# A change to a kernel

A Trainium2 kernel in raw Bass for eight cores. Each change is traced through the code before it is run; then its result is given, and at the end why.

## The inputs

From the reference program:

~~~python
kernel_name = 'mk_seq_postln_d1_jaxref_1024_7b060e'
def setup_inputs(seed: int = 0):
    np.random.seed(seed)
    _w = jnp.asarray
    def _L0_attn_setup():
        import jax, jax.numpy as jnp
        import numpy as np
        import math
        B, S, E, H = (2, 2048, 1024, 16)
        D = E // H
        WINDOW = 512
        EPS = 1e-05
        def _layernorm(x, gamma, beta):
            mu = jnp.mean(x, axis=-1, keepdims=True)
            var = jnp.var(x, axis=-1, keepdims=True)
            return (x - mu) * jax.lax.rsqrt(var + EPS) * gamma + beta
        key = jax.random.key(seed)
        ks = jax.random.split(key, 5)
        return {'x': jax.random.normal(ks[0], (B, S, E), jnp.float32), 'W_qkv': jax.random.normal(ks[1], (E, 3 * E), jnp.float32) * E ** (-0.5), 'b_qkv': jax.random.normal(ks[2], (3 * E,), jnp.float32) * 0.02, 'q_gamma': jnp.ones((D,), jnp.float32), 'q_beta': jnp.zeros((D,), jnp.float32), 'k_gamma': jnp.ones((D,), jnp.float32), 'k_beta': jnp.zeros((D,), jnp.float32), 'W_out': jax.random.normal(ks[3], (E, E), jnp.float32) * E ** (-0.5), 'b_out': jax.random.normal(ks[4], (E,), jnp.float32) * 0.02}
    _L0_attn_in = _L0_attn_setup()
    def _L0_ffn_setup():
        import jax, jax.numpy as jnp
        import numpy as np
        EPS_RMS = 1e-06
        EPS_ACT = 1e-05
        def simple_rms_norm(x):
            ms = jnp.mean(jnp.square(x), axis=-1, keepdims=True)
            return x * jax.lax.rsqrt(ms + EPS_RMS)
        def activation_quant(x):
            absmax = jnp.max(jnp.abs(jax.lax.stop_gradient(x)), axis=-1, keepdims=True)
            scale = 127.0 / jnp.clip(absmax, EPS_ACT, None)
            q = jnp.clip(jnp.round(x * scale), -128.0, 127.0) / scale
            return x + jax.lax.stop_gradient(q - x)
        key = jax.random.key(seed)
        k1, k2, k3 = jax.random.split(key, 3)
        B, S, D_IN, D_OUT = (8, 8192, 1024, 1024)
        x = jax.random.normal(k1, (B, S, D_IN), dtype=jnp.float32)
        w_int8 = jax.random.randint(k2, (D_OUT, D_IN), -128, 128, dtype=jnp.int32)
        weight_scale = jnp.float32(127.0 / 0.06)
        bias = jax.random.normal(k3, (D_OUT,), dtype=jnp.float32) * 0.01
        return {'x': x, 'w_int8': w_int8, 'weight_scale': weight_scale, 'bias': bias}
    _L0_ffn_in = _L0_ffn_setup()
    _d = {
        "L0_attn_x": _L0_attn_in["x"],
        "L0_attn_W_qkv": _L0_attn_in["W_qkv"],
        "L0_attn_b_qkv": _L0_attn_in["b_qkv"],
        "L0_attn_q_gamma": _L0_attn_in["q_gamma"],
        "L0_attn_q_beta": _L0_attn_in["q_beta"],
        "L0_attn_k_gamma": _L0_attn_in["k_gamma"],
        "L0_attn_k_beta": _L0_attn_in["k_beta"],
        "L0_attn_W_out": _L0_attn_in["W_out"],
        "L0_attn_b_out": _L0_attn_in["b_out"],
        "L0_ffn_w_int8": _L0_ffn_in["w_int8"],
        "L0_ffn_weight_scale": _L0_ffn_in["weight_scale"],
        "L0_ffn_bias": _L0_ffn_in["bias"],
    }
    _x0 = _d["L0_attn_x"]
    _d["L0_attn_x"] = jax.random.normal(jax.random.fold_in(jax.random.key(seed), 1), (8, 2048, 1024), dtype=_x0.dtype)
    del _x0
    return _d
~~~

## The kernel

This version passes the check below. Parts that the changes do not touch are left out, as marked.

~~~python
import numpy as np
import ml_dtypes
import contextlib
import math
import concourse.bass as bass
import concourse.mybir as mybir
from concourse.bass_utils import run_bass_kernel_spmd
F32 = mybir.dt.float32
BF16 = mybir.dt.bfloat16
I32 = mybir.dt.int32
AF = mybir.ActivationFunctionType
ALU = mybir.AluOpType
AX = mybir.AxisListType
BF16NP = ml_dtypes.bfloat16
S = 2048
E = 1024
H = 16
D = 64
NT = S // 128
NG = NT // 4
NP = NG * 8
ALPHA = 0.5
MAGIC = 12582912.0
DEN = 2.0 ** -60
NKEY = 63
FIRST = -3
FOLD = 6
TAIL = NT - 4
U_R4 = ([(4, 0, 0, 4)], "diag0")
U_R3 = ([(3, 0, 0, 4)], "far3")
U_R20 = ([(2, 0, 0, 3), (0, 384, 0, 1)], "far23")
U_R57 = ([(5, 0, 1, 3), (7, 384, 3, 1)], "diag03")
U_R16 = ([(1, 0, 0, 2), (6, 256, 2, 2)], "far1diag2")
U_R6 = ([(6, 256, 2, 2)], "diag2")
def units(g):
    return [U_R4, U_R57, U_R6] if g == 0 else [U_R4, U_R3, U_R20, U_R57, U_R16]
def base(p):
    return 3 * p if p < 8 else 24 + 5 * (p - 8)
def pv_units(s, j):
    out = []
    if 0 <= s < NP:
        out += [(s, i) for i in {3: [0, 1], 4: [2]}.get(j, [])]
    if 8 <= s - 1 < NP:
        out += [(s - 1, i) for i in {0: [3], 1: [4]}.get(j, [])]
    return out
def proj_tile(s):
    g, c = s // 8 - 1, s % 8
    return 4 * g + c if c < 4 and 0 <= g < NG - 1 else None
def ffn_tile(s):
    t = proj_tile(s - 4)
    return t
def chunk(s):
    return s + 3 if 0 <= s + 3 < NP else None
def v_units(s):
    return [(v, v // 8, v % 4, v % 8 // 4)
            for v in {-3: [], -2: [0, 1], -1: [2, 3]}.get(s, [s + 4]) if v < NP]
def build_nc():
    nc = bass.Bass("TRN2", target_bir_lowering=False)
    def dram(n, shape, dt_=F32):
        return nc.dram_tensor(n, shape, dt_, kind="ExternalInput").ap()
    d_x = dram("x", [S, E])
    d_xT = dram("xT", [NG, 128, 8, 512])
    d_wqk = dram("wqk", [8, 128, 8, 256])
    d_wv = dram("wv", [128, 8, E])
    d_wo = dram("wo", [128, 8, E])
    d_w8 = dram("w8", [128, 8, E], I32)
    d_cv = dram("cv", [128, 32])
    d_bo = dram("bo", [128, E])
    d_fb = dram("fb", [128, E])
    d_cb = dram("cb", [128, 896], BF16)
    d_pc = dram("pc", [128, 128])
    d_out = nc.dram_tensor("out", [S, E], F32, kind="ExternalOutput").ap()
    st = contextlib.ExitStack()
    with st:
        def sb(n, s, dt_):
            return st.enter_context(nc.sbuf_tensor(n, s, dt_)).ap()
        def ps(n, s, dt_):
            return st.enter_context(nc.psum_tensor(n, s, dt_)).ap()
        def sem(n):
            return st.enter_context(nc.semaphore(n))
        wqk = sb("wqk_s", [128, 8 * 8 * 256], BF16).rearrange("p (c k n) -> p c k n", k=8, n=256)
        wv = sb("wv_s", [128, 8 * E], BF16).rearrange("p (k n) -> p k n", n=E)
        wo = sb("wo_s", [128, 8 * E], BF16).rearrange("p (k n) -> p k n", n=E)
        wf = sb("wf_s", [128, 8 * E], BF16).rearrange("p (k n) -> p k n", n=E)
        xT = [sb("xT%d" % i, [128, 8 * 512], BF16).rearrange("p (k n) -> p k n", n=512)
              for i in range(2)]
        kT = sb("kT", [128, 8 * 1024], BF16).rearrange("p (c n) -> p c n", n=1024)
        qa = [sb("qa%d" % i, [128, 8 * 512], BF16).rearrange("p (c n) -> p c n", n=512)
              for i in range(2)]
        vt = sb("vt", [128, 8 * 8 * 192], BF16).rearrange("p (t c n) -> p t c n", c=8, n=192)
        pT = [sb("pT%d" % i, [128, 1024], BF16) for i in range(4)]
        xh_all = sb("xh", [128, 4 * E], F32)
        xh = [xh_all[:, i * E:(i + 1) * E] for i in range(4)]
        wst = [xh_all[:, i * 2048:(i + 1) * 2048] for i in range(2)]
        q8 = [sb("q8_%d" % i, [128, E], BF16) for i in range(2)]
        q8T = [sb("q8T%d" % i, [128, E], BF16) for i in range(2)]
        zb = [sb("zb%s" % n, [128, 512], BF16) for n in "qk"]
        sq = [sb("sq%s" % n, [128, 512], BF16) for n in "qk"]
        lnv = sb("lnv", [128, 1024], F32)
        nrm = sb("nrm", [128, 512], BF16)
        q8s = sb("q8s", [128, 512], BF16)
        bd = sb("bd", [128, 512], BF16)
        crep = sb("crep", [128, 512], BF16)
# ... lines 104 to 184 left out
        def half(ap, h):
            return ap[:, h * 512:(h + 1) * 512]
        def both(ap, c0, c1):
            return ap.rearrange("p (h n) -> p h n", n=512)[:, :, c0:c1]
        def sync_program(e):
            e.dma_start(out=cv, in_=d_cv).then_inc(s_const, 16)
# ... lines 191 to 198 left out
            for t in range(NT):
                if t < 4:
                    e.wait_ge(s_cen, 8)
                    e.wait_ge(s_cen2, 8)
                else:
                    if t - 4 < TAIL - 1:
                        e.wait_ge(s_out, t - 3)
                    else:
                        e.wait_ge(s_out2, 1)
                    e.dma_start(out=d_out[(t - 4) * 128:(t - 3) * 128, :], in_=xh[t % 4]
# ... lines 209 to 212 left out
            for t in range(NT - 4, NT):
                if t < NT - 1:
                    e.wait_ge(s_out2, t - TAIL + 2)
                else:
                    e.wait_ge(s_out, TAIL)
                e.dma_start(out=d_out[t * 128:(t + 1) * 128, :], in_=xh[t % 4]
# ... lines 219 to 221 left out
        def tensor_program(e):
            free = {}
            def take(bank):
                if bank in free:
                    e.wait_ge(*free[bank])
# ... lines 227 to 239 left out
            def var(n, i):
                take("d1")
                e.wait_ge(s_sq, 2 * n + i + 1)
                e.matmul(d1, blk, sq[i], start=True, stop=True).then_inc(s_var, 1)
                free["d1"] = (s_lnv, 2 * n + i + 1)
            def guard(n):
                take("d1")
                e.wait_ge(s_q8s, n + 1)
                e.wait_ge(s_bd, n + 1)
                for i in range(4):
                    m = e.matmul(d1[:, i * 128:(i + 1) * 128], q8s[:, i * 128:(i + 1) * 128],
                                 bd[:, i * 128:(i + 1) * 128], start=True, stop=True)
                m.then_inc(s_gd, 1)
                free["d1"] = (s_cr, n + 1)
            def shift(n):
                take("d1")
                for i in range(4):
                    m = e.matmul(d1[:, i * 128:(i + 1) * 128], crep[:, i * 128:(i + 1) * 128],
                                 id32, start=True, stop=True)
                m.then_inc(s_C, 1)
                free["d1"] = (s_qp, n + 1)
            def v(u, g, i, hf):
                take("d0")
                if u % 8 == 0:
                    e.wait_ge(s_xT[g % 2], 16 * (g // 2 + 1))
                if u % 4 == 0 and g == 0:
                    e.wait_ge(s_wv[hf], 16)
                for k in range(8):
                    m = e.matmul(d0, xT[g % 2][:, k, i * 128:(i + 1) * 128], half(wv[:, k], hf),
                                 start=(k == 0), stop=(k == 7))
                m.then_inc(s_V, 1)
                free["d0"] = (s_vev, u + 1)
            def proj(t, hf):
                g, i = t // 4, t % 4
                take("d0")
                e.wait_ge(s_at, 8 * g + 8)
                for k in range(8):
                    m = e.matmul(d0, qa[g % 2][:, k, i * 128:(i + 1) * 128], half(wo[:, k], hf),
                                 start=(k == 0), stop=(k == 7))
                m.then_inc(s_proj, 1)
                free["d0"] = (s_h, 2 * t + hf + 1)
            def ffn(t, hf):
                take("d0")
                e.wait_ge(s_q8e, t + 1)
                if t == 0:
                    e.wait_ge(s_w8, 16)
                for k in range(8):
                    m = e.matmul(d0, q8T[t % 2][:, k * 128:(k + 1) * 128], half(wf[:, k], hf),
                                 start=(k == 0), stop=(k == 7))
                m.then_inc(s_ffn, 1)
                free["d0"] = (s_y, 2 * t + hf + 1)
            def q8_transposes(t):
                take("d1")
                e.wait_ge(s_q8, t + 1)
                for k in range(8):
                    m = e.transpose(d1b[:, k * 128:(k + 1) * 128],
                                    q8[t % 2][:, k * 128:(k + 1) * 128], ident)
                m.then_inc(s_q8T, 1)
                free["d1"] = (s_q8e, t + 1)
            def scores(p, u):
                g, c = p // 8, p % 8
                k = base(p) + u
                if u == 0:
                    e.wait_ge(s_qp, p + 1)
                if k >= 2:
                    e.wait_ge(s_exp, k - 1)
                for r, col, q0, nq in units(g)[u][0]:
                    slot = (4 * g - 4 + r) % 8
                    for h in range(2):
                        m = e.matmul(sc[k % 2][:, h * 512 + col:h * 512 + col + nq * 128],
                                     kT[64 * h:64 * h + 64, c, slot * 128:(slot + 1) * 128],
                                     qa[g % 2][64 * h:64 * h + 64, c, q0 * 128:(q0 + nq) * 128],
                                     start=True, stop=True)
                m.then_inc(s_S, 1)
            def pv(p, u):
                g, c = p // 8, p % 8
                k = base(p) + u
                if u == 0:
                    if p:
                        e.wait_ge(s_at, p)
                    e.wait_ge(s_vev, 8 * g + 4 * (c // 4) + 4)
                e.wait_ge(s_pm, k + 1)
                pieces = units(g)[u][0]
                last_u = len(units(g)) - 1
                for i, (r, col, q0, nq) in enumerate(pieces):
                    slot = (4 * g - 4 + r) % 8
                    for h in range(2):
                        m = e.matmul(ov[h][:, q0 * 128:(q0 + nq) * 128],
                                     vt[:, slot, c, 64 * h:64 * h + 128],
                                     pT[k % 4][:, h * 512 + col:h * 512 + col + nq * 128],
                                     start=(u == 0), stop=(u == last_u and i == len(pieces) - 1))
                m.then_inc(s_pv, 1)
            e.wait_ge(s_const, 48)
            e.matmul(d0[:, 0:16], pc, cv[:, 8:24], start=True, stop=True).then_inc(s_bmm, 1)
            free["d0"] = (s_pre, 2)
            for s in range(FIRST, NP):
                n = chunk(s)
                tp, tf = proj_tile(s), ffn_tile(s)
                tq = proj_tile(s - 3)
                for j in range(5):
                    if 0 <= s < NP and j < len(units(s // 8)):
                        scores(s, j)
                    if n is not None and j < 2:
                        z(n, j)
                    if j == 0 and FIRST + 2 <= s <= 8:
                        e.wait_ge(s_cr, s + 2)
                        shift(s + 1)
                    if j == 2:
                        for vu in v_units(s):
                            v(*vu)
                    if j >= 3 and tp is not None:
                        proj(tp, j - 3)
                    if j >= 3 and tf is not None:
                        ffn(tf, j - 3)
                    for p, u in pv_units(s, j):
                        pv(p, u)
                    if j == 0 and tq is not None:
                        q8_transposes(tq)
                    if n is not None and 1 <= j <= 2:
                        var(n, j - 1)
                    if j == 3 and chunk(s - 1) is not None:
                        guard(n - 1 if n is not None else NP - 1)
                    if j == 4 and s >= 8 and chunk(s - 1) is not None:
                        e.wait_ge(s_cr, chunk(s - 1) + 1)
                        shift(chunk(s - 1))
                    if s == FOLD and j >= 3:
                        take("d0")
                        e.wait_ge(s_wo, 16)
                        for k in range(8):
                            m = e.matmul(d0, bvr[:, k, :], half(wo[:, k], j - 3),
                                         start=(k == 0), stop=(k == 7))
                        m.then_inc(s_bmm, 1)
                        free["d0"] = (s_bo, j - 2)
            def proj_part(bank, t, hf, ks):
                for k in ks:
                    m = e.matmul(bank, qa[1][:, k, (t % 4) * 128:(t % 4 + 1) * 128],
                                 half(wo[:, k], hf), start=(k == 0), stop=(k == 7))
                if k == 7:
                    m.then_inc(s_proj, 1)
            def ffn_tail(t, bank):
                e.wait_ge(s_q8e2, t - TAIL + 1)
                for hf in range(2):
                    for k in range(8):
                        m = e.matmul(half(bank, hf), q8T[t % 2][:, k * 128:(k + 1) * 128],
                                     half(wf[:, k], hf), start=(k == 0), stop=(k == 7))
                    m.then_inc(s_ffn, 1)
            def transposes_tail(t, bank):
                e.wait_ge(s_q8, t + 1)
                for k in range(8):
                    m = e.transpose(bank.bitcast(BF16)[:, k * 128:(k + 1) * 128],
                                    q8[t % 2][:, k * 128:(k + 1) * 128], ident)
                m.then_inc(s_q8T, 1)
            take("d1")
            e.wait_ge(s_at, NP - 1)
            proj_part(d1, TAIL, 0, range(7))
            for p, u in pv_units(NP, 0) + pv_units(NP, 1):
                pv(p, u)
            take("d0")
            proj_part(d0, TAIL, 1, range(7))
            e.wait_ge(s_at, NP)
            proj_part(d1, TAIL, 0, [7])
            proj_part(d0, TAIL, 1, [7])
            e.wait_ge(s_exp, base(NP))
            for hf in range(2):
                proj_part(half(sc[0], hf), TAIL + 1, hf, range(8))
            for hf in range(2):
# ... lines 406 to 423 left out
        def vector_program(e):
            step = [0]
            def mark(i):
                step[0] += 1
                i.then_inc(s_dv, 1)
            def centre(c):
                w = wst[c % 2].rearrange("p (s u) -> p s u", u=64)
                wm = wmean[c % 2]
                e.wait_ge(s_wst[c % 2], 16 * (c // 2 + 1))
                if c >= 2:
                    e.wait_ge(s_cen2, c - 1)
                mark(e.tensor_reduce(out=wm, in_=w, axis=AX.X, op=ALU.add))
                e.wait_ge(s_dv, step[0])
                e.tensor_single_scalar(out=wm, in_=wm, scalar=1.0 / 64, op=ALU.mult
                                       ).then_inc(s_wm, 1)
                e.wait_ge(s_wm, c + 1)
                e.tensor_tensor(
                    out=wqk[:, c, 0:4].rearrange("p k (s u) -> p (k s) u", u=64),
                    in0=w[:, 0:16], in1=wm[:, 0:16].rearrange("p (s u) -> p s u", u=1)
                    .broadcast_to([128, 16, 64]), op=ALU.subtract).then_inc(s_cen, 1)
            def scale_q(n):
                e.wait_ge(s_rstd, n + 1)
                e.tensor_mul(nrm, zb[0], half(lnv, 0)).then_inc(s_nq, 1)
            def queries(n):
                g, c = n // 8, n % 8
                e.wait_ge(s_nq, n + 1)
                if n:
                    e.wait_ge(s_gd, n)
                e.tensor_scalar(out=q8s, in0=nrm, scalar1=gq8, scalar2=bq8,
                                op0=ALU.mult, op1=ALU.add).then_inc(s_q8s, 1)
                e.wait_ge(s_q8s, n + 1)
                if g >= 2:
                    e.wait_ge(s_proj, 8 * (g - 1))
                mark(e.tensor_scalar(out=qa[g % 2][:, c, :], in0=q8s, scalar1=gk, scalar2=None,
                                     op0=ALU.mult))
            def keys(n):
                g, c = n // 8, n % 8
                e.wait_ge(s_q8s, n + 1)
                e.tensor_mul(nrm, zb[1], half(lnv, 1)).then_inc(s_nk, 1)
                e.wait_ge(s_nk, n + 1)
                if n >= 16:
                    e.wait_ge(s_S, base(n - 7))
                slot = (4 * g) % 8
                e.tensor_scalar(out=kT[:, c, slot * 128:(slot + 4) * 128], in0=nrm,
                                scalar1=ALPHA, scalar2=None, op0=ALU.add).then_inc(s_kp, 1)
            def guard_max(n):
                dv = d1.rearrange("p (s u) -> p s u", u=64)
                e.wait_ge(s_gd, n + 1)
                if n < 8:
                    mark(e.tensor_reduce(out=gmax[:, 0:2], in_=dv[:, 0:2, 0:1], axis=AX.X,
                                         op=ALU.max, negate=True))
                    mark(e.tensor_reduce(out=gmax[:, 2:8], in_=dv[:, 2:8, 0:NKEY], axis=AX.X,
                                         op=ALU.max, negate=True))
                else:
                    mark(e.tensor_reduce(out=gmax, in_=dv[:, :, 0:NKEY], axis=AX.X, op=ALU.max,
                                         negate=True))
                e.wait_ge(s_dv, step[0])
                if n:
                    e.wait_ge(s_C, n)
                else:
                    e.wait_ge(s_pre, 2)
                e.tensor_tensor(
# ... lines 486 to 489 left out
            def shift_queries(n):
                q = qa[n // 8 % 2][:, n % 8, :]
                e.wait_ge(s_C, n + 1)
                e.tensor_add(q, d1, q).then_inc(s_qp, 1)
            def v_evict(u, g, i, hf):
                e.wait_ge(s_V, u + 1)
                dst = vt[:, (4 * g + i) % 8, 4 * hf:4 * hf + 4, :].rearrange(
                    "p c (s u) -> p c s u", u=64)
                e.tensor_copy(out=dst[:, :, 0:3:2, :],
                              in_=d0.rearrange("p (c s u) -> p c s u", s=2, u=64)
                              ).then_inc(s_vev, 1)
            def attn_out(p):
                g, c = p // 8, p % 8
                e.wait_ge(s_rec, p + 1)
                for h in range(2):
                    r = slice(64 * h, 64 * h + 64)
                    m = e.tensor_mul(qa[g % 2][r, c, :], ov[h][r, :], rec[r, :])
                    if h == 0:
                        mark(m)
                    else:
                        m.then_inc(s_at, 1)
            def h_evict(t, hf):
                L = stats[t % 4]
                e.wait_ge(s_proj, 2 * t + hf + 1)
                if hf == 0:
                    e.wait_ge(s_xb, t + 1)
                h = half(xh[t % 4], hf)
                e.tensor_add(h, d0, h).then_inc(s_h, 1)
                e.wait_ge(s_h, 2 * t + hf + 1)
                mark(e.bn_stats(out=L[:, 6 * hf:6 * hf + 6], in_=h))
                if hf == 1:
                    e.wait_ge(s_dv, step[0])
                    e.bn_aggr(out=L[:, 12:14], in_=L[:, 0:12]).then_inc(s_mv, 1)
            def first_norm(t):
                L = stats[t % 4]
                e.wait_ge(s_r1, t + 1)
                e.tensor_scalar(out=L[:, 23:24], in0=L[:, 12:13], scalar1=L[:, 14:15],
                                scalar2=-1.0, op0=ALU.mult, op1=ALU.mult).then_inc(s_mr, 1)
                e.tensor_scalar(out=L[:, 15:16], in0=L[:, 13:14], scalar1=L[:, 14:15],
                                scalar2=L[:, 14:15], op0=ALU.mult, op1=ALU.mult
                                ).then_inc(s_ms, 1)
            def abs_max(t):
                L, x1 = stats[t % 4], xh[t % 4]
                e.wait_ge(s_x1, t + 1)
                mark(e.tensor_reduce(out=L[:, 17:18], in_=x1, axis=AX.X, op=ALU.max,
                                     apply_absolute_value=True))
            def quant_scales(t):
                L = stats[t % 4]
                e.wait_ge(s_r2, t + 1)
                e.wait_ge(s_dv, step[0])
                mark(e.tensor_scalar(out=L[:, 18:19], in0=L[:, 17:18], scalar1=L[:, 16:17],
                                     scalar2=1e-5, op0=ALU.mult, op1=ALU.max))
                e.wait_ge(s_dv, step[0])
                mark(e.reciprocal(out=L[:, 19:20], in_=L[:, 18:19]))
                mark(e.tensor_scalar(out=L[:, 21:22], in0=L[:, 18:19], scalar1=wsr,
                                     scalar2=1.0 / 127, op0=ALU.mult, op1=ALU.mult))
                e.wait_ge(s_dv, step[0] - 1)
                mark(e.tensor_scalar(out=L[:, 20:21], in0=L[:, 19:20], scalar1=L[:, 16:17],
                                     scalar2=127.0, op0=ALU.mult, op1=ALU.mult))
            def quantise(t):
                L, x1 = stats[t % 4], xh[t % 4]
                e.wait_ge(s_dv, step[0])
                if t:
                    e.wait_ge(s_q8, t)
                if t >= 2:
                    e.wait_ge(s_q8T, t - 1)
                for hf in range(2):
                    e.wait_ge(s_dv, step[0])
                    mark(e.tensor_scalar(out=qtmp, in0=half(x1, hf), scalar1=L[:, 20:21],
                                         scalar2=MAGIC, op0=ALU.mult, op1=ALU.add))
                    e.wait_ge(s_dv, step[0])
                    m = e.tensor_scalar(out=half(q8[t % 2], hf), in0=qtmp, scalar1=MAGIC,
                                        scalar2=None, op0=ALU.subtract)
                    if hf == 0:
                        mark(m)
                    else:
                        m.then_inc(s_q8, 1)
            def q8T_evict(t):
                e.wait_ge(s_q8T, t + 1)
                if t >= 2:
                    e.wait_ge(s_ffn, 2 * (t - 1))
                e.tensor_copy(out=q8T[t % 2], in_=d1b).then_inc(s_q8e, 1)
            def y_evict(t, hf):
                L = stats[t % 4]
                e.wait_ge(s_ffn, 2 * t + hf + 1)
                if hf == 0:
                    e.wait_ge(s_xf, t + 1)
                y = half(xh[t % 4], hf)
                e.scalar_tensor_tensor(out=y, in0=d0, scalar=L[:, 21:22], in1=y,
                                       op0=ALU.mult, op1=ALU.add).then_inc(s_y, 1)
                e.wait_ge(s_y, 2 * t + hf + 1)
                mark(e.bn_stats(out=L[:, 6 * hf:6 * hf + 6], in_=y))
                if hf == 1:
                    e.wait_ge(s_dv, step[0])
                    e.bn_aggr(out=L[:, 12:14], in_=L[:, 0:12]).then_inc(s_mv2, 1)
            def second_norm(t):
                L, y = stats[t % 4], xh[t % 4]
                e.wait_ge(s_r3, t + 1)
                e.tensor_scalar(out=y, in0=y, scalar1=L[:, 12:13], scalar2=L[:, 14:15],
                                op0=ALU.subtract, op1=ALU.mult).then_inc(s_out, 1)
            mark(e.memset(eps5, 1e-5))
            mark(e.memset(eps6, 1e-6))
            mark(e.memset(lden, math.log(DEN)))
            e.wait_ge(s_const, 48)
            mark(e.tensor_scalar(out=hv[:, 0:2], in0=cv[:, 0:2], scalar1=0.125, scalar2=None,
                                 op0=ALU.mult))
            mark(e.scalar_tensor_tensor(out=kap, in0=gk, scalar=-ALPHA, in1=cv[:, 3:4],
                                        op0=ALU.mult, op1=ALU.add))
            e.wait_ge(s_dv, step[0])
            mark(e.tensor_scalar(out=hv[:, 6:8], in0=cv[:, 5:7], scalar1=gk, scalar2=None,
                                 op0=ALU.mult))
            e.tensor_scalar(out=hv[:, 8:10], in0=cv[:, 5:7], scalar1=kap, scalar2=None,
                            op0=ALU.mult).then_inc(s_pre, 1)
            e.wait_ge(s_bmm, 1)
            e.tensor_copy(out=bqk, in_=d0[:, 0:16]).then_inc(s_pre, 1)
            centre(0)
            for s in range(FIRST, NP):
                m1, m2 = chunk(s - 1), chunk(s - 2)
                tp, tf = proj_tile(s), ffn_tile(s)
                tb, tc, tq, to = (proj_tile(s - 1), proj_tile(s - 2), proj_tile(s - 3),
                                  ffn_tile(s - 1))
                if m1 is not None:
                    scale_q(m1)
                if s > 8 and m2 is not None:
                    shift_queries(m2)
                if m1 is not None:
                    queries(m1)
                    keys(m1)
                if s <= 8 and m2 is not None:
                    shift_queries(m2)
                if 1 <= s <= 8:
                    attn_out(s - 1)
                if tq is not None:
                    q8T_evict(tq)
                if s + 4 < 8:
                    centre(s + 4)
                if tc is not None:
                    quant_scales(tc)
                    quantise(tc)
                if to is not None and chunk(s) is not None:
                    second_norm(to)
                for vu in v_units(s):
                    v_evict(*vu)
                if s > 8:
                    attn_out(s - 1)
                if to is not None and chunk(s) is None:
                    second_norm(to)
                if tb is not None:
                    first_norm(tb)
                for hf in range(2):
                    if tp is not None:
                        h_evict(tp, hf)
                    if tf is not None:
                        y_evict(tf, hf)
                    if s == FOLD:
                        if hf == 0:
                            e.wait_ge(s_rep, 32)
                        e.wait_ge(s_bmm, 2 + hf)
                        e.tensor_add(half(bo, hf), d0, half(bo, hf)).then_inc(s_bo, 1)
                    if hf == 0 and m1 is not None:
                        guard_max(m1)
                if tb is not None:
                    abs_max(tb)
                if s == -1:
                    e.tensor_copy(out=bvr, in_=cv[:, 24:32].rearrange("p (k u) -> p k u", u=1)
                                  .broadcast_to([128, 8, 128])).then_inc(s_pre, 1)
            def statistics(t, ready):
                L = stats[t % 4]
                for hf in range(2):
                    mark(e.bn_stats(out=L[:, 6 * hf:6 * hf + 6], in_=half(xh[t % 4], hf)))
                e.wait_ge(s_dv, step[0])
                e.bn_aggr(out=L[:, 12:14], in_=L[:, 0:12]).then_inc(ready, 1)
            def h_tail(t, bank):
                e.wait_ge(s_proj, 2 * t + 2)
                e.wait_ge(s_xb, t + 1)
                e.tensor_add(xh[t % 4], bank, xh[t % 4]).then_inc(s_h, 2)
                e.wait_ge(s_h, 2 * t + 2)
            def y_tail(t, bank):
                e.wait_ge(s_ffn, 2 * t + 2)
                e.wait_ge(s_xf, t + 1)
                e.scalar_tensor_tensor(out=xh[t % 4], in0=bank, scalar=stats[t % 4][:, 21:22],
                                       in1=xh[t % 4], op0=ALU.mult, op1=ALU.add
                                       ).then_inc(s_y, 2)
                e.wait_ge(s_y, 2 * t + 2)
                statistics(t, s_mv2)
            def quant_tail(t):
                abs_max(t)
                quant_scales(t)
                quantise(t)
            attn_out(NP - 1)
            e.wait_ge(s_xb, TAIL + 1)
            for hf in range(2):
                h = half(xh[TAIL % 4], hf)
                e.wait_ge(s_proj, 2 * TAIL + hf + 1)
                e.tensor_add(h, [d1, d0][hf], h).then_inc(s_h, 1)
            e.wait_ge(s_h, 2 * TAIL + 2)
            statistics(TAIL, s_mv)
            h_tail(TAIL + 1, sc[0])
            first_norm(TAIL)
            statistics(TAIL + 1, s_mv)
            quant_tail(TAIL)
            h_tail(TAIL + 2, sc[1])
            first_norm(TAIL + 1)
            statistics(TAIL + 2, s_mv)
            quant_tail(TAIL + 1)
            h_tail(TAIL + 3, sc[0])
# ... lines 696 to 703 left out
            y_tail(TAIL + 3, sc[0])
            second_norm(TAIL + 3)
        def scalar_program(e):
            step = [0]
            def mark(i):
                step[0] += 1
                i.then_inc(s_ac, 1)
            def z_evict(n, i):
                e.wait_ge(s_z, 2 * n + i + 1)
                if n:
                    e.wait_ge(s_nk if i else s_nq, n)
                else:
                    e.wait_ge(s_pre, 2)
                col = 8 * i + n % 8
                e.activation(out=zb[i], in_=d0, func=AF.Identity, bias=bqk[:, col:col + 1]
                             ).then_inc(s_zb, 1)
            def ln_var(n, i):
                e.wait_ge(s_var, 2 * n + i + 1)
                e.activation(out=half(lnv, i), in_=d1, func=AF.Ln, bias=eps5).then_inc(s_lnv, 1)
            def exp_unit(p, u):
                k = base(p) + u
                e.wait_ge(s_S, k + 1)
                if k >= 4:
                    e.wait_ge(s_pv, k - 3)
                if units(p // 8)[u] is U_R6:
                    e.activation(out=both(pT[k % 4], 256, 512), in_=both(sc[k % 2], 256, 512),
                                 func=AF.Exp).then_inc(s_exp, 1)
                else:
                    e.activation(out=pT[k % 4], in_=sc[k % 2], func=AF.Exp).then_inc(s_exp, 1)
            def denominators(p):
                e.wait_ge(s_pv, base(p + 1))
                if p:
                    e.wait_ge(s_at, p)
                mark(e.activation(out=rec[0:64, :], in_=ov[0][64:128, :], func=AF.Ln,
                                  scale=DEN))
                mark(e.activation(out=rec[64:128, :], in_=ov[1][0:64, :], func=AF.Ln,
                                  scale=DEN))
                e.wait_ge(s_ac, step[0])
                e.activation(out=rec, in_=rec, func=AF.Exp, bias=lden, scale=-1.0).then_inc(s_rec, 1)
            def rstd(L, c_in, c_out, eps, ready):
                mark(e.activation(out=L[:, 22:23], in_=L[:, c_in:c_in + 1], func=AF.Ln, bias=eps))
                e.wait_ge(s_ac, step[0])
                e.activation(out=L[:, c_out:c_out + 1], in_=L[:, 22:23], func=AF.Exp, scale=-0.5
                             ).then_inc(ready, 1)
            def first_norm(t):
                L, x1 = stats[t % 4], xh[t % 4]
                e.wait_ge(s_mr, t + 1)
                e.activation(out=x1, in_=x1, func=AF.Identity, bias=L[:, 23:24],
                             scale=L[:, 14:15]).then_inc(s_x1, 1)
            def rstd1(t):
                e.wait_ge(s_mv, t + 1)
                rstd(stats[t % 4], 13, 14, eps5, s_r1)
            def rms(t):
                e.wait_ge(s_ms, t + 1)
                rstd(stats[t % 4], 15, 16, eps6, s_r2)
            def rstd2(t):
                e.wait_ge(s_mv2, t + 1)
                rstd(stats[t % 4], 13, 14, eps5, s_r3)
            for s in range(FIRST, NP):
                n = chunk(s)
                tb, to = proj_tile(s - 1), ffn_tile(s - 1)
                if s >= 0:
                    exp_unit(s, 0)
                if 1 <= s <= 8:
                    denominators(s - 1)
                if n is not None:
                    z_evict(n, 0)
                if to is not None and n is not None:
                    rstd2(to)
                if s >= 0:
                    exp_unit(s, 1)
                if n is not None:
                    z_evict(n, 1)
                    ln_var(n, 0)
                if tb is not None:
                    rstd1(tb)
                if s > 8:
                    denominators(s - 1)
                if s >= 0:
                    exp_unit(s, 2)
                if to is not None and n is None:
                    rstd2(to)
                if n is not None:
                    ln_var(n, 1)
                if s >= 8:
                    exp_unit(s, 3)
                if n is not None:
                    e.wait_ge(s_lnv, 2 * n + 2)
                    e.activation(out=lnv, in_=lnv, func=AF.Exp, scale=-0.5).then_inc(s_rstd, 1)
                if tb is not None:
                    first_norm(tb)
                if s >= 8:
                    exp_unit(s, 4)
                if tb is not None:
                    rms(tb)
            def q8T_tail(t, bank):
                e.wait_ge(s_q8T, t + 1)
                e.wait_ge(s_ffn, 2 * (t - 1))
                e.copy(out=q8T[t % 2], in_=bank.bitcast(BF16)).then_inc(s_q8e2, 1)
            denominators(NP - 1)
            rstd2(TAIL - 1)
            for t in [TAIL, TAIL + 1]:
                rstd1(t)
                first_norm(t)
                rms(t)
            q8T_tail(TAIL, ov[0])
            rstd1(TAIL + 2)
            first_norm(TAIL + 2)
            rms(TAIL + 2)
            q8T_tail(TAIL + 1, ov[1])
            rstd1(TAIL + 3)
            rstd2(TAIL)
            first_norm(TAIL + 3)
            rms(TAIL + 3)
            q8T_tail(TAIL + 2, ov[0])
            rstd2(TAIL + 1)
            q8T_tail(TAIL + 3, ov[1])
            rstd2(TAIL + 2)
            rstd2(TAIL + 3)
        def gpsimd_program(e):
            def square(n, i):
                e.wait_ge(s_zb, 2 * n + i + 1)
                if n:
                    e.wait_ge(s_var, 2 * n + i - 1)
                e.tensor_mul(sq[i], zb[i], zb[i]).then_inc(s_sq, 1)
            def centre(c):
                w = wst[c % 2].rearrange("p (s u) -> p s u", u=64)
                wm = wmean[c % 2]
                e.wait_ge(s_wm, c + 1)
                e.tensor_tensor(
                    out=wqk[:, c, 4:8].rearrange("p k (s u) -> p (k s) u", u=64),
                    in0=w[:, 16:32], in1=wm[:, 16:32].rearrange("p (s u) -> p s u", u=1)
                    .broadcast_to([128, 16, 64]), op=ALU.subtract).then_inc(s_cen2, 1)
            def mask(p, u):
                k = base(p) + u
                t = pT[k % 4]
                how = units(p // 8)[u][1]
                far, diag = masks[:, 0:128], masks[:, 256:384]
                e.wait_ge(s_exp, k + 1)
                def on(c0, c1, m):
                    w = c1 - c0
                    mb = m.rearrange("p (h n) -> p h n", h=1).broadcast_to([128, 2, w])
                    return e.tensor_mul(both(t, c0, c1), both(t, c0, c1), mb)
                if how == "diag0":
                    m = on(0, 128, diag)
                elif how == "far3":
                    m = on(384, 512, far)
                elif how == "far23":
                    m = on(256, 512, masks[:, 0:256])
                elif how == "far1diag2":
                    m = on(128, 384, masks[:, 128:384])
                elif how == "diag2":
                    m = on(256, 384, diag)
                else:
                    on(0, 128, diag)
                    m = on(384, 512, diag)
                m.then_inc(s_pm, 1)
            def guard_keys(n):
                g, c = n // 8, n % 8
                e.wait_ge(s_kp, n + 1)
                if n:
                    e.wait_ge(s_gd, n)
                src = kT[:, c, :].rearrange("p (i n) -> p i n", n=128)
                at = [((4 * g + i - 1) % 8 if g or i else 0) for i in range(4)]
                for h in range(2):
                    dst = bd.rearrange("p (i n) -> p i n", n=128)[:, :, 64 * h:64 * h + NKEY]
                    for i0, i1 in [(0, 1), (1, 4)]:
                        m = e.tensor_scalar(out=dst[:, i0:i1, :],
                                            in0=src[:, at[i0]:at[i0] + i1 - i0, 0:NKEY],
                                            scalar1=gkh[h], scalar2=kaph[h],
                                            op0=ALU.mult, op1=ALU.add)
                m.then_inc(s_bd, 1)
            def add_bias(t, row, ready):
                e.tensor_add(xh[t % 4], xh[t % 4], row).then_inc(ready, 1)
            e.dma_start(out=xT[0], in_=d_xT[0]).then_inc(s_xT[0], 16)
            e.memset(vt[:, :, :, 64:128], 1.0)
            e.wait_ge(s_pre, 1)
            for h in range(2):
                col = bd.rearrange("p (i n) -> p i n", n=128)[:, :, 64 * h + 63:64 * h + 64]
                m = e.tensor_copy(out=col, in_=kaph[h].rearrange("p (i u) -> p i u", u=1)
                                  .broadcast_to([128, 4, 1]))
            m.then_inc(s_pl, 1)
            e.wait_ge(s_pl, 1)
            centre(0)
            for s in range(FIRST, NP):
                n, m1 = chunk(s), chunk(s - 1)
                if s == -3:
                    e.dma_start(out=wv[:, :, 0:512], in_=d_wv[:, :, 0:512]).then_inc(s_wv[0], 16)
                if s == -1:
                    e.dma_start(out=wv[:, :, 512:E], in_=d_wv[:, :, 512:E]).then_inc(s_wv[1], 16)
                    e.dma_start(out=xT[1], in_=d_xT[1]).then_inc(s_xT[1], 16)
                if s == 3:
                    e.dma_start(out=bo, in_=d_bo).then_inc(s_rep, 16)
                    e.dma_start(out=fb, in_=d_fb).then_inc(s_rep, 16)
                    e.dma_start(out=wo, in_=d_wo).then_inc(s_wo, 16)
                if s == 5:
                    e.dma_start(out=wf, in_=d_w8).then_inc(s_w8, 16)
                tx, tg = proj_tile(s + 1), proj_tile(s - 2)
                if s >= 5 and s % 8 == 5 and s // 8 + 2 < NG:
                    g = s // 8 + 2
                    e.wait_ge(s_V, 8 * (g - 2) + 8)
                    e.wait_ge(s_z, 16 * (g - 2) + 16)
                    e.dma_start(out=xT[g % 2], in_=d_xT[g]).then_inc(s_xT[g % 2], 16)
                for j in range(5):
                    if n is not None and 1 <= j <= 2:
                        square(n, j - 1)
                    if j == 4 and s + 4 < 8:
                        centre(s + 4)
                    if j == 2 and m1 is not None:
                        guard_keys(m1)
                    if 0 <= s < NP and j < len(units(s // 8)):
                        mask(s, j)
                    if j == 3 and tx is not None:
                        if tx == 0:
                            e.wait_ge(s_bo, 2)
                        e.wait_ge(s_xh[tx % 4], 16 * (tx // 4 + 1))
                        add_bias(tx, bo, s_xb)
                    if j == 3 and tg is not None:
                        if tg == 0:
                            e.wait_ge(s_rep, 32)
                        e.wait_ge(s_q8, tg + 1)
                        add_bias(tg, fb, s_xf)
            def bias_tail(t):
                e.wait_ge(s_xh[t % 4], 16 * (t // 4 + 1))
                add_bias(t, bo, s_xb)
            def x1_tail(t):
                e.wait_ge(s_q8, t + 1)
                add_bias(t, fb, s_xf)
            def norm_tail(t):
                L, y = stats[t % 4], xh[t % 4]
                e.wait_ge(s_r3, t + 1)
                e.tensor_scalar(out=y, in0=y, scalar1=L[:, 12:13], scalar2=L[:, 14:15],
                                op0=ALU.subtract, op1=ALU.mult).then_inc(s_out2, 1)
            bias_tail(TAIL)
            norm_tail(TAIL - 1)
            bias_tail(TAIL + 1)
            bias_tail(TAIL + 2)
            bias_tail(TAIL + 3)
            x1_tail(TAIL)
            x1_tail(TAIL + 1)
            norm_tail(TAIL)
            x1_tail(TAIL + 2)
            norm_tail(TAIL + 1)
            x1_tail(TAIL + 3)
            norm_tail(TAIL + 2)
        with nc.Block() as block:
            @block.sync
            def _(e):
                sync_program(e)
            @block.tensor
            def _(e):
                tensor_program(e)
            @block.vector
            def _(e):
                vector_program(e)
            @block.scalar
            def _(e):
                scalar_program(e)
            @block.gpsimd
            def _(e):
                gpsimd_program(e)
    return nc
def constants():
    i = np.arange(128)
    far = (i[:, None] > i[None, :]).astype(np.float32)
    diag = (i[:, None] <= i[None, :]).astype(np.float32)
    eye = np.eye(128, dtype=np.float32)
    blk = (i[:, None] // 64 == i[None, :] // 64).astype(np.float32) / 64
    cb = np.concatenate([eye, eye / 32, blk, far, far, diag, diag], axis=1).astype(BF16NP)
    return cb, eye - blk
def kernel(L0_attn_x, L0_attn_W_qkv, L0_attn_b_qkv, L0_attn_q_gamma,
           L0_attn_q_beta, L0_attn_k_gamma, L0_attn_k_beta, L0_attn_W_out,
# ... lines 976 to 982 left out
    for i, a in enumerate([L0_attn_q_gamma, L0_attn_q_beta, L0_attn_k_gamma, L0_attn_k_beta]):
        cv[:, i] = np.tile(np.asarray(a, np.float32), 2)
# ... lines 985 to 988 left out
    def by_partition(a):
        return np.ascontiguousarray(a.reshape(8, 128, E).transpose(1, 0, 2))
    com = {
        "wqk": np.ascontiguousarray(
# ... lines 993 to 998 left out
        "bo": np.tile(np.asarray(L0_attn_b_out, np.float32), (128, 1)),
        "fb": np.tile(np.asarray(L0_ffn_bias, np.float32), (128, 1)),
# ... lines 1001 to 1003 left out
    in_maps = [dict(com, x=np.ascontiguousarray(x[i]), xT=np.ascontiguousarray(
        x[i].reshape(NG, 512, 8, 128).transpose(0, 3, 2, 1))) for i in range(8)]
    res = run_bass_kernel_spmd(nc, in_maps, core_ids=list(range(8)))
    return np.stack([np.asarray(r["out"], dtype=np.float32)
                     for r in res.results], axis=0)
~~~

## The check

Each version is built for the chip and then run in the instruction-level simulator with its race detector on. The run must end, and the outputs must be finite and agree with the reference within bounds. A version can fail by a data race, a semaphore race, a deadlock, NaN or inf, wrong values, a read of memory that it has not written, or a refusal by the build. The simulator fills memory that was never written with NaN and refuses most reads of bytes that still belong to an earlier tile.

## Change 1, to the kernel above

~~~diff
--- before.py
+++ after.py
@@ -43,12 +43,20 @@
     if 8 <= s - 1 < NP:
         out += [(s - 1, i) for i in {0: [3], 1: [4]}.get(j, [])]
     return out
+PROJ = {8: 0, 10: 1, 12: 2, 14: 3, 16: 4, 18: 5, 20: 6, 22: 7, 24: 8, 25: 9, 27: 10, 28: 11}
+FFN = {(11, 3): 0, (13, 3): 1, (15, 3): 2, (17, 3): 3, (19, 3): 4, (21, 3): 5, (23, 3): 6,
+       (26, 3): 7, (29, 0): 8, (29, 3): 9, (30, 3): 10, (31, 3): 11}
 def proj_tile(s):
-    g, c = s // 8 - 1, s % 8
-    return 4 * g + c if c < 4 and 0 <= g < NG - 1 else None
-def ffn_tile(s):
-    t = proj_tile(s - 4)
-    return t
+    return PROJ.get(s)
+def ffn_halves(s, j):
+    return [(t, j - j0) for (s0, j0), t in FFN.items() if s0 == s and 0 <= j - j0 < 2]
+def ffn_tiles(s):
+    return [t for (s0, j0), t in FFN.items() if s0 == s]
+def bias_tile(s, j):
+    if (s, j) == (28, 2):
+        return TAIL - 1
+    t = PROJ.get(s + 1) if j == 3 else None
+    return None if t == TAIL - 1 else t
 def chunk(s):
     return s + 3 if 0 <= s + 3 < NP else None
 def v_units(s):
@@ -334,8 +342,7 @@
             free["d0"] = (s_pre, 2)
             for s in range(FIRST, NP):
                 n = chunk(s)
-                tp, tf = proj_tile(s), ffn_tile(s)
-                tq = proj_tile(s - 3)
+                tp, tq = proj_tile(s), proj_tile(s - 3)
                 for j in range(5):
                     if 0 <= s < NP and j < len(units(s // 8)):
                         scores(s, j)
@@ -349,8 +356,8 @@
                             v(*vu)
                     if j >= 3 and tp is not None:
                         proj(tp, j - 3)
-                    if j >= 3 and tf is not None:
-                        ffn(tf, j - 3)
+                    for th in ffn_halves(s, j):
+                        ffn(*th)
                     for p, u in pv_units(s, j):
                         pv(p, u)
                     if j == 0 and tq is not None:
@@ -605,9 +612,7 @@
             centre(0)
             for s in range(FIRST, NP):
                 m1, m2 = chunk(s - 1), chunk(s - 2)
-                tp, tf = proj_tile(s), ffn_tile(s)
-                tb, tc, tq, to = (proj_tile(s - 1), proj_tile(s - 2), proj_tile(s - 3),
-                                  ffn_tile(s - 1))
+                tp, tb, tc, tq = [proj_tile(s - i) for i in range(4)]
                 if m1 is not None:
                     scale_q(m1)
                 if s > 8 and m2 is not None:
@@ -621,26 +626,32 @@
                     attn_out(s - 1)
                 if tq is not None:
                     q8T_evict(tq)
+                for th in ffn_halves(s, 0):
+                    y_evict(*th)
                 if s + 4 < 8:
                     centre(s + 4)
+                for th in ffn_halves(s, 1):
+                    y_evict(*th)
                 if tc is not None:
                     quant_scales(tc)
                     quantise(tc)
-                if to is not None and chunk(s) is not None:
-                    second_norm(to)
+                if chunk(s) is not None:
+                    for to in ffn_tiles(s - 1):
+                        second_norm(to)
                 for vu in v_units(s):
                     v_evict(*vu)
                 if s > 8:
                     attn_out(s - 1)
-                if to is not None and chunk(s) is None:
-                    second_norm(to)
+                if chunk(s) is None:
+                    for to in ffn_tiles(s - 1):
+                        second_norm(to)
                 if tb is not None:
                     first_norm(tb)
                 for hf in range(2):
                     if tp is not None:
                         h_evict(tp, hf)
-                    if tf is not None:
-                        y_evict(tf, hf)
+                    for th in ffn_halves(s, 3 + hf):
+                        y_evict(*th)
                     if s == FOLD:
                         if hf == 0:
                             e.wait_ge(s_rep, 32)
@@ -761,15 +772,16 @@
                 rstd(stats[t % 4], 13, 14, eps5, s_r3)
             for s in range(FIRST, NP):
                 n = chunk(s)
-                tb, to = proj_tile(s - 1), ffn_tile(s - 1)
+                tb = proj_tile(s - 1)
                 if s >= 0:
                     exp_unit(s, 0)
                 if 1 <= s <= 8:
                     denominators(s - 1)
                 if n is not None:
                     z_evict(n, 0)
-                if to is not None and n is not None:
-                    rstd2(to)
+                if n is not None:
+                    for to in ffn_tiles(s - 1):
+                        rstd2(to)
                 if s >= 0:
                     exp_unit(s, 1)
                 if n is not None:
@@ -781,8 +793,9 @@
                     denominators(s - 1)
                 if s >= 0:
                     exp_unit(s, 2)
-                if to is not None and n is None:
-                    rstd2(to)
+                if n is None:
+                    for to in ffn_tiles(s - 1):
+                        rstd2(to)
                 if n is not None:
                     ln_var(n, 1)
                 if s >= 8:
@@ -898,7 +911,7 @@
                     e.dma_start(out=wo, in_=d_wo).then_inc(s_wo, 16)
                 if s == 5:
                     e.dma_start(out=wf, in_=d_w8).then_inc(s_w8, 16)
-                tx, tg = proj_tile(s + 1), proj_tile(s - 2)
+                tg = proj_tile(s - 2)
                 if s >= 5 and s % 8 == 5 and s // 8 + 2 < NG:
                     g = s // 8 + 2
                     e.wait_ge(s_V, 8 * (g - 2) + 8)
@@ -913,7 +926,8 @@
                         guard_keys(m1)
                     if 0 <= s < NP and j < len(units(s // 8)):
                         mask(s, j)
-                    if j == 3 and tx is not None:
+                    tx = bias_tile(s, j)
+                    if tx is not None:
                         if tx == 0:
                             e.wait_ge(s_bo, 2)
                         e.wait_ge(s_xh[tx % 4], 16 * (tx // 4 + 1))
~~~

### Trace

1. Hunks in diff order.
 - Helpers: `proj_tile` becomes the table `PROJ`. `FFN`, `ffn_halves`, `ffn_tiles` and `bias_tile` replace `ffn_tile`.
 - Tensor: `tp`, `tq` come from the table, and `ffn(*th)` runs per (s, j). These use d0, q8T, `s_ffn`.
 - Vector: `tp, tb, tc, tq` are rebuilt. `y_evict` moves to slots 0, 1, 3, 4, and `second_norm` loops over `ffn_tiles(s - 1)`. These touch d0, xh, stats, `s_y`, `s_mv2`, `s_out`.
 - Scalar: `rstd2` loops over `ffn_tiles(s - 1)` (`s_r3`).
 - Gpsimd: `tx = bias_tile(s, j)` moves the bias of tile 11 to (28, 2) (`s_xb`, xh).

2. Coverage of the tables. `PROJ` values are 0..11, each once, in rising order. `FFN` values are 0..11, also rising. `ffn_halves(29, 1)` gives (8, 1), and `ffn_halves(29, 3)` gives (9, 0). `ffn_tiles(29)` gives [8, 9]. Every count in `s_proj`, `s_ffn`, `s_h`, `s_y` therefore still rises in tile order, and no tile is missed.

3. First trip, s = 8. Tensor: `proj(0, 0)` waits `s_at` >= 8. Vector runs `attn_out(7)` at s = 8 because `1 <= s <= 8`, ahead of `h_evict(0, 0)`. `s_xb` >= 1 comes from `bias_tile(7, 3)` = 0. `proj(0, 1)` takes d0 on `s_h` >= 1, which `h_evict(0, 0)` gives at the end of vector's s = 8. `queries(10)`, earlier in that trip, has g = 1 and does not wait on `s_proj`. The trip completes.

4. Is FFN tile 0 at (11, 3) too early? `rms(0)` runs at scalar s = 9 and `quantise(0)` at vector s = 10 (`tc` = 0). `q8_transposes(0)` is at tensor (11, 0), and `q8T_evict(0)` is at vector s = 11, before `y_evict(0, 0)`. `s_xf` >= 1 comes from gpsimd (10, 3), after `s_q8` >= 1. The weights wait `s_w8` >= 16 stands in `ffn`. At s = 12 scalar's `rstd2(0)` needs `s_mv2` >= 1, given at s = 11, and `second_norm(0)` follows on `s_r3` >= 1. The chain is ordered.

5. Tiles 1 and 2. `PROJ` puts them at s = 10 and 12, with their bias at (9, 3) and (11, 3). Tile 1 is quantised at s = 12, where `if t: e.wait_ge(s_q8, t)` is met by tile 0 at s = 10. Its transpose is at (13, 0) and its FFN at (13, 3). Stats and xh are indexed `t % 4`, so tiles 0..3 do not collide. After tensor's s = 12, `s_proj` is 6, and after vector's s = 12, `s_h` is 6. At s = 13 no projection exists, since `PROJ.get(13)` is None.

6. The projection was also what released `qa`. `queries(n)` holds
 `if g >= 2: e.wait_ge(s_proj, 8 * (g - 1))`,
 before it writes `qa[g % 2][:, c, :]`. Which trip first has g = 2? `m1 = chunk(s - 1)` = s + 2, so m1 = 16 at s = 14. The demand is `s_proj` >= 8, meaning both halves of tiles 0..3. Before the change tile 3 was projected at s = 11. Now `PROJ[14]` = 3.

7. Vector at s = 14 issues `scale_q(16)`, `shift_queries(15)`, then `queries(16)`. `s_proj` stands at 6 from step 5, so vector needs both `proj(3, 0)` and `proj(3, 1)`, which tensor issues at (14, 3) and (14, 4). Can tensor supply them while vector stands there? `proj(3, 0)` ends with `free["d0"] = (s_h, 2 * t + hf + 1)` = (`s_h`, 7). `proj(3, 1)` begins with `take("d0")`, hence `wait_ge(s_h, 7)`. The seventh increment of `s_h` is `h_evict(3, 0)`, in the `for hf in range(2)` loop of vector's s = 14, after `queries(16)` in program order. Vector therefore waits for `s_proj` = 8, tensor reaches at most 7, and `s_h` stays at 6.

8. Could another engine raise either count? In the printed lines `s_proj` is incremented only by `proj` and by `proj_part` after the loop. `s_h` is incremented only by `h_evict` and the tail after the loop. Lines 227 to 239 (which hold `z`) are left out and are not relied on. Vector is one in-order stream, so no later instruction of it can pass the blocked wait. Tensor's only reordering, by the Trainium skill's TensorE page, is a weight load pulled ahead; matmuls keep program order, so it does not help.

9. A second closure of the same cycle, possibly met sooner. Scalar's `z_evict(17, 1)` at s = 14 waits `e.wait_ge(s_nk if i else s_nq, n)`, which is `s_nk` >= 17. That is the increment of `keys(16)`, which comes after `queries(16)` on vector. Scalar stops there, having read no second z chunk from d0. Tensor's `var(17, 1)` at j = 2 needs `s_sq` >= 36, which needs `s_zb` >= 36, which needs that same `z_evict`. So tensor cannot even leave j = 2 to reach `proj(3, 0)`, and `s_proj` stays at 6. Both routes lead back to vector's wait.

10. Correction check on the trip number: `queries(m1)` receives `chunk(13)` = 16, as `return s + 3` gives 16, and 16 // 8 = 2. The count holds. The same fault would return at s = 22: `queries(24)` needs `s_proj` >= 16, and `PROJ[22]` = 7.

11. Remaining places, briefly. `bias_tile(28, 2)` yields tile 11, and `bias_tile(27, 3)` yields None by its last line, so tile 11 is biased once. Its trip lies past s = 14 and is not reached. The FFN at (29, 0) takes d0 with `y_evict` at slot 0, after `q8T_evict`; it is not reached either. No operand shape or buffer changes, so no build rule on operands or space is newly touched.

12. Up to s = 13 the handshakes traced are ordered, with no unordered access found. `guard_max` and `sync_program` are partly left out and do not bear on the cycle. At s = 14 the cycle vector `queries(16)` -> `s_proj` 8 -> tensor -> scalar `z_evict(17, 1)` -> `s_nk` 17 -> vector `keys(16)` holds on every schedule. The forecast is a deadlock.

Verdict before the run: it deadlocks (chance of passing: 2 in 100).

### Result

The version deadlocked.

~~~text
DeadlockException: Deadlock detected!
simulate(): machine quiescent with 5 timeline(s) still parked — deadlock:
  Core 0: DVE waits for PE, PE waits for ACT, ACT waits for DVE.
  Core 0: DVE is stuck at I-4309 (EventSemaphore, just before kernel.py:464): proj_done (Sem126) is 6 and must be >= 8. PE I-1629 (Matmult, kernel.py:285) would add 1, but comes 26 instructions after I-1603, where PE is stuck; 25 more instructions would add to it.
  Core 0: PE is stuck at I-1603 (EventSemaphore, just before kernel.py:276): zb_ready (Sem152) is 35 and must be >= 36. ACT I-5856 (Activation, kernel.py:729) would add 1, but comes 1 instruction after I-5855, where ACT is stuck; 28 more instructions would add to it.
  Core 0: ACT is stuck at I-5855 (EventSemaphore, just before kernel.py:729): zk_read (Sem134) is 16 and must be >= 17. DVE I-4312 (TensorTensor, kernel.py:469) would add 1, but comes 3 instructions after I-4309, where DVE is stuck; 15 more instructions would add to it.
  Core 0: PL is stuck at I-6982 (EventSemaphore, just before kernel.py:841): zb_ready (Sem152) is 35 and must be >= 36. ACT I-5856 (Activation, kernel.py:729) would add 1, but comes 1 instruction after I-5855, where ACT is stuck; 28 more instructions would add to it.
  Core 0: SP is stuck at I-85 (EventSemaphore, just before kernel.py:216): out_ready (Sem149) is 1 and must be >= 2. DVE I-4336 (TensorScalarPtr, kernel.py:595) would add 1, but comes 27 instructions after I-4309, where DVE is stuck; 10 more instructions would add to it.
~~~

## Trying a fix

Steps 6 to 9 found it: `proj_done` 6 of 8 is the wait in `queries(16)`, and `zb_ready` 35 of 36 and `zk_read` 16 of 17 close step 9's cycle. `PROJ` must place tile 3 by trip 13 and, per step 10, tile 7 by trip 21.

~~~diff
--- before.py
+++ after.py
@@ -44,5 +44,5 @@
         out += [(s - 1, i) for i in {0: [3], 1: [4]}.get(j, [])]
     return out
-PROJ = {8: 0, 10: 1, 12: 2, 14: 3, 16: 4, 18: 5, 20: 6, 22: 7, 24: 8, 25: 9, 27: 10, 28: 11}
+PROJ = {8: 0, 10: 1, 12: 2, 13: 3, 16: 4, 18: 5, 20: 6, 21: 7, 24: 8, 25: 9, 27: 10, 28: 11}
 FFN = {(11, 3): 0, (13, 3): 1, (15, 3): 2, (17, 3): 3, (19, 3): 4, (21, 3): 5, (23, 3): 6,
        (26, 3): 7, (29, 0): 8, (29, 3): 9, (30, 3): 10, (31, 3): 11}
~~~

`s_proj` reaches 8 in trip 13 and 16 in trip 21, one trip before `queries(16)` and `queries(24)` ask. New risk: those trips also hold FFN tiles 1 and 5. Tensor and vector both alternate projection half and FFN half on `d0`, and their `xh` and `stats` slots differ. Tiles 3 and 7 still transpose before their FFN trips 17 and 26. The trips after 14, such as the double FFN in 29, remain unrun. Chance of passing: 88 in 100.

The patched version passed the check.

The run confirms the cure: with tile 3 at 13 and tile 7 at 21 the patched version passed, late trips included; it was not run on a chip. No wait was added or dropped. It gives up the even spacing before those two tiles, which now share trips 13 and 21 with FFN tiles 1 and 5. The failing run never reached s = 22, so the move of tile 7 rests on the code's arithmetic and was not tested alone.

## Why change 1 failed

A wait in an in-order stream must not stand ahead of the work that feeds it. Before the change tile 3 ran at s = 11 and tile 7 at s = 19, so both counts were full when `queries` asked. The Trainium skill's page on debugging hangs lists an unsatisfiable set of semaphore waits as a cause of hangs, so a chip would hang too (not run).

The trace in hindsight. The forecast of a deadlock was right. Steps 6, 7 and 9 decided it. Step 9 closes its cycle through `var(17, 1)`, which would block too, but PE stops a little earlier: the message puts it at an `EventSemaphore` just before kernel.py:276. That is the matmul of `v`, nine lines above that of `proj` at 285, and j = 2 issues `v` before `var(17, 1)`. The wait on `zb_ready` is then the one that `take("d0")` sets in `v`. That the bank waits on this count rests on the left-out `z`. Step 10's second fault, at s = 22, was not reached in the failing run, and the patched version lacks it. The failing run left unproved what steps 10 and 11 say of later trips; the patched version ran through those trips, with step 11's `bias_tile` and the FFN at (29, 0) unchanged, and passed.

To carry over. When work is moved to a later trip of software-pipelined loops, recount each buffer-reuse wait on its completion semaphore, here `s_proj` before `qa` is rewritten. Neither the instructions that give the full count nor anything that they wait for may depend on work that stands behind that wait in its own stream. Here each projection half needs vector's eviction of the half before it, so the last half has to be issued in a trip before the one whose early instructions demand the count.
